# A change to a kernel

A Trainium2 kernel in raw Bass. Each change is traced through the code before it is run; then its result is given, and at the end why.

## The kernel

This version passes the check below. Parts that the changes do not touch are left out, as marked.

~~~python
import concourse.bass as bass
from concourse import mybir
from collections import namedtuple
from contextlib import ExitStack
F32 = mybir.dt.float32
BF16 = mybir.dt.bfloat16
I32 = mybir.dt.int32
F8 = mybir.dt.float8e4
ALU = mybir.AluOpType
ACT = mybir.ActivationFunctionType
AX = mybir.AxisListType
P = 128
G = 8
U = 4
# ... lines 15 to 18 left out
CHUNKS = 7
# ... lines 20 to 22 left out
RECORD = 35
# ... lines 24 to 27 left out
        self.tiles = self.groups * G
# ... lines 29 to 38 left out
        self.near_groups = self.near_tiles // G
# ... lines 40 to 75 left out
def build(nc, L, src_idx, dst_tiles, dst_groups, x_in, attr, l0_params, l1_params, l2_params,
          l3_params, l1_layers, l2_layers, out):
    D, H, DH = L.dim, L.heads, L.dim // L.heads
    B, NG, NT = L.blocks, L.groups, L.tiles
    ITER = NG // U
    NS, NEAR, FARG = L.strips, L.near_tiles, L.far_groups
    COLS = param_columns(D)
    ROW0 = D + H
    ACCW = D + H + 1
    ctx = ExitStack()
    with ctx:
# ... lines 87 to 101 left out
        ROWS = CHUNKS * SLOTS
        records = scratch("edge_records", (NS * P * ROWS, RECORD), F32)
# ... lines 104 to 111 left out
        ident = sb("ident", [P, P], F32)
# ... lines 113 to 117 left out
        assert B <= 256
# ... lines 119 to 129 left out
        pass_block = sb("pass_block", [1, NG], I32)
# ... lines 131 to 133 left out
        windows = sb("windows", [1, 1], I32)
# ... lines 135 to 144 left out
        stage = sb("stage", [P, B, ROW0], F32)
# ... lines 146 to 157 left out
        kept_row = x_inner_flat[:, B * 3 * H + 3 * NEAR:B * 3 * H + 4 * NEAR].bitcast(I32)
        assert 4 * B * H <= NT and 2 * NT <= B * D // 2 and B * 3 * H + 4 * NEAR <= B * D
# ... lines 160 to 163 left out
        idx_buf = sb("idx_buf", [P, U, G], I32)
        rows_space = sb("rows_buf", [P, U * G * 3 * D], BF16)
        rows_buf = rows_space[:, 0:2 * U * G * ROW0].bitcast(F32).rearrange("p (u g w) -> p u g w", u=U, g=G)
        far_rows = rows_space[:, :].rearrange("p (u g n) -> p u g n", u=U, g=G)
# ... lines 168 to 173 left out
        strip_block = sb("strip_block", [1, NS], I32)
# ... lines 175 to 177 left out
        slice_i = sb("slice_i", [1, 1], I32)
        slices = sb("slices", [1, 1], I32)
# ... lines 180 to 185 stand in the diff
        products_flat = onehot[:, 1, :, :].rearrange("p g e -> p (g e)")
        products = products_flat.rearrange("p (s t d) -> p s t d", s=2, t=G)
# ... lines 188 to 193 left out
        record_buf = [
# ... lines 195 to 226 left out
        rows_flat = rows_space[:, 0:2 * U * G * ROW0].bitcast(F32)
        node_x = rows_flat[:, 0:2 * C * D].rearrange("p (s b d) -> p s b d", s=2, d=D)
        node_t = rows_flat[:, 2 * C * D:4 * C * D].rearrange("p (s j n) -> p s j n", s=2, n=P)
        dst_i = tmp[:, :, :].rearrange("p b d -> p (b d)")[:, 0:NT].bitcast(I32)
        dst_part = x_inner[:, :, :].rearrange("p b d -> p (b d)")[:, 0:NT].bitcast(I32)
# ... lines 232 to 234 left out
        groups_i = stage_flat[0:GP, 0:GR * G * P].bitcast(I32).rearrange("p (r e) -> p r e", r=GR)
        groups_f = acc_flat[0:GP, 0:GR * G * P].rearrange("p (r e) -> p r e", r=GR)
        span = sb("span", [P, 4, max(GR, 2)], F32)
        span_i = sb("span_i", [P, 2, GR], I32)
        base_i = x_inner_flat[:, NT:NT + 3 * NG].bitcast(I32).rearrange("p (n g) -> p n g", n=3)
        span_row = x_inner_flat[:, NT + 3 * NG:NT + 6 * NG].rearrange("p (n g) -> p n g", n=3)
        banks = ps("banks", [P, 8, 512], F32)
        bank = [banks[:, n, :] for n in range(8)]
# ... lines 243 to 251 left out
        s_chunk_x = sem("s_chunk_x")
# ... lines 253 to 266 left out
        s_turn = sem("s_turn")
        s_idx = [sem(f"s_idx{u}") for u in range(U)]
        s_rows = [sem(f"s_rows{u}") for u in range(U)]
# ... lines 270 to 274 left out
        s_hid = sem("s_hid")
        s_act_hid = sem("s_act_hid")
# ... lines 277 to 279 left out
        s_split = sem("s_split")
# ... lines 281 to 290 left out
        s_logit = sem("s_logit")
# ... lines 292 to 326 left out
        with nc.Block() as block:
            @block.sync
            def _(sp):
                sp.dma_start(dst_i, dst_tiles).then_inc(s_load, 16)
                sp.dma_start(groups_i, dst_groups.rearrange("(p r) e -> p r e", r=GR)).then_inc(s_idx[0], 16)
                sp.dma_start(params0, l0_params).then_inc(s_idx[1], 16)
                sp.dma_start(x_outer[:, :, :], x_in.rearrange("(b p) d -> p b d", p=P)).then_inc(s_idx[1], 16)
# ... lines 334 to 339 left out
                sp.wait_ge(s_idx[1], 32)
# ... lines 341 to 370 left out
                def then(instruction):
                    d.add(instruction)
                    dve.wait_ge(s_dve, d.count)
# ... lines 374 to 397 left out
        edge_meta = tmp_flat[:, NT:NT + 3 * NEAR].rearrange("p (t n) -> p t n", n=3)
        edge_row = tmp_flat[:, NT + 3 * NEAR:NT + 4 * NEAR].bitcast(I32)
# ... lines 400 to 410 left out
        before = small[:, at:at + P]
# ... lines 412 to 430 left out
        with nc.Block() as block:
            @block.sync
            def _(sp):
                sp.dma_start(strip_edges, dst_groups[0:L.near_groups, :].rearrange("(s g) e -> s (g e)", s=NS)).then_inc(s_idx[2], 16)
                sp.dma_start(src_near.rearrange("p (g t) -> p g t", t=G),
                             src_idx[0:L.near_groups, :, :].rearrange("g p t -> p g t")).then_inc(s_idx[0], 16)
                sp.dma_start(next_near[0:P - 1, :], dst_tiles[1:P, 0:NEAR]).then_inc(s_idx[1], 16)
                sp.dma_start(next_near[P - 1:P, :], dst_tiles[0:1, 1:NEAR + 1]).then_inc(s_idx[1], 16)
# ... lines 439 to 445 left out
            def _(act):
                act.wait_ge(s_idx[2], 16)
                act.wait_ge(s_idx[0], 16)
                act.wait_ge(s_idx[1], 32)
# ... lines 450 to 480 left out
            def _(dve):
                d = Steps(s_dve)
                def then(instruction):
                    d.add(instruction)
                    dve.wait_ge(s_dve, d.count)
                def by_strip(t):
                    return t.rearrange("p (s t) -> p s t", t=W)
                dve.wait_ge(s_idx[2], 16)
# ... lines 489 to 493 left out
                dve.wait_ge(s_idx[0], 16)
# ... lines 495 to 497 left out
                dve.wait_ge(s_idx[1], 32)
# ... lines 499 to 515 left out
                then(dve.tensor_reduce(out=bad[:, 1:2], in_=strip_f[:, 2, :], op=ALU.max, axis=AX.X))
# ... lines 517 to 519 left out
                then(dve.tensor_copy(edge_meta[:, :, 1], work_i))
# ... lines 521 to 524 left out
                def cells(s):
# ... lines 526 to 528 left out
                    dve.tensor_reduce(out=in_lane[s % 2], in_=in_cell[s % 2][:, :, 1:W + 1], op=ALU.add,
                                      axis=AX.X).then_inc(s_hot, 1)
                def rank(s):
# ... lines 532 to 537 left out
                    then(dve.tensor_reduce(out=rank_f[:, s * W:(s + 1) * W], in_=ranks[s % 2].rearrange("p c t -> p t c"),
                                           op=ALU.add, axis=AX.X))
# ... lines 540 to 545 left out
                then(dve.tensor_reduce(out=bad[:, 2:3], in_=most, op=ALU.max, axis=AX.X))
# ... lines 547 to 561 left out
                then(dve.tensor_tensor(by_strip(edge_row), by_strip(place_f),
# ... lines 563 to 575 left out
                then(dve.tensor_copy(ident_bf[:, :], ident[:, :]))
# ... lines 577 to 579 left out
                then(dve.tensor_scalar(strip_low[:, :], strip_place[:, :], iota_p[:, :], gathered_near[:, :], ALU.is_le, ALU.mult))
                then(dve.tensor_scalar(strip_high[:, :], strip_place[:, :], iota_p[:, :], gathered_near[:, :], ALU.is_gt, ALU.mult))
# ... lines 582 to 587 stand in the diff
        pass_slices = nc.values_load(slices[0:1, 0:1], min_val=1, max_val=L.blocks_used * L.slices,
                                     skip_runtime_bounds_check_because="it is 1 or the number of blocks of every slice")
        pass_cell_slices = nc.values_load(cell_slices[0:1, 0:1], min_val=1, max_val=L.blocks_used * L.cell_slices,
                                          skip_runtime_bounds_check_because="it is 1 or the number of blocks of every slice")
        def each_group(engine, body):
            with engine.Fori(0, ITER - 1) as i:
                for u in range(U):
                    body(i * U + u, i, u, U)
            for u in range(U):
                body((ITER - 1) * U + u, ITER - 1, u, U - 1 - u)
        def of_group(t, g):
            return t[bass.ds(g, 1), :, :].rearrange("o p e -> (o p) e")
        def index_loads(sp, indices, after_rows=None, beside=None):
            for u in range(U):
                sp.dma_start(idx_buf[:, u, :], of_group(indices, u)).then_inc(s_idx[u], 16)
            def body(g, i, u, ahead):
                if beside:
                    beside(g, i, u)
                sp.wait_ge(s_rows[u], (i + 1) * (16 * G))
                if after_rows:
                    after_rows(g, i, u)
                if ahead >= U:
                    sp.dma_start(idx_buf[:, u, :], of_group(indices, g + U)).then_inc(s_idx[u], 16)
            each_group(sp, body)
        def gather(pool, source, slot_rows, wait_free):
            with pool.Fori(0, ITER) as i:
                for u in range(U):
                    pool.wait_ge(s_idx[u], (i + 1) * 16)
                    wait_free(pool, i * U + u, i, u)
                    pool.sem_inc(s_turn, 1)
                    for t in range(G):
                        pool.indirect_dma_start(
                            out=slot_rows(u, t), out_offset=None, in_=source,
                            in_offset=bass.IndirectOffsetOnAxis(ap=idx_buf[:, u, t:t + 1], axis=0),
                        ).then_inc(s_rows[u], 16)
# ... lines 623 to 649 left out
        def sum_group(pe, g, slot, rows, width, hot=None):
# ... lines 651 to 666 left out
        def open_slice(dve, iota_bank, far, keys, inside):
            d = Steps(s_dve)
            tiles = keys[:, 0:far * G]
# ... lines 670 to 699 left out
        def each_strip_pair(engine, body):
            with engine.Fori(0, (NS - 1) // 2) as i:
                for h in range(2):
                    body(i * 2 + h, i, h, True)
            body(NS - 1, (NS - 1) // 2, 0, False)
        def strip_pass(block):
            @block.sync
            def _(sp):
                first = sp.value_load(slice_i[0:1, 0:1], min_val=0, max_val=NG - FARG)
                sp.sem_inc(s_slice, 1)
                def far_indices(g, u):
                    sp.dma_start(idx_buf[:, u, :], of_group(src_idx, first + g)).then_inc(s_idx[u], 16)
# ... lines 712 to 715 left out
                def strip(s, i, h):
                    for k in range(CHUNKS):
                        sp.wait_ge(s_chunk_used, s * CHUNKS + (k + 1))
                        sp.sem_inc(s_turn, 1)
                        sp.dma_start(hot_words[:, k, :], strip_slice(s + 1, k)).then_inc(s_chunk[k], 16)
                with sp.Fori(0, (NS - 3) // 2) as i:
                    for h in range(2):
                        for n in range(2):
                            u = 2 * h + n
                            sp.wait_ge(s_rows[u], (i + 1) * (16 * G))
                            sp.sem_inc(s_turn, 1)
# ... lines 727 to 731 left out
            def _(pool):
                with pool.Fori(0, FARG // U) as i:
                    for u in range(U):
                        pool.wait_ge(s_idx[u], (i + 1) * 16)
                        pool.wait_ge(s_sum, i * U + (u + 1))
                        pool.sem_inc(s_turn, 1)
                        for t in range(G):
                            pool.indirect_dma_start(
                                out=far_rows[:, u, t, :], out_offset=None, in_=table3,
                                in_offset=bass.IndirectOffsetOnAxis(ap=idx_buf[:, u, t:t + 1], axis=0),
                            ).then_inc(s_rows[u], 16)
            @block.scalar
            def _(act):
                def strip(s, i, h, last):
                    for k in range(CHUNKS):
                        for q in range(OPS):
                            width = len(cells_of(k, q)) * 3 * D
                            act.wait_ge(s_cells, s * (CHUNKS * OPS) + (k * OPS + q + 1))
                            act.activation(cell_rows[:, q, 0:width], bank[q][:, 0:width], ACT.Copy).then_inc(s_cells_sb, 1)
                each_strip_pair(act, strip)
            @block.tensor
            def _(pe):
# ... lines 754 to 790 left out
                def strip(s, i, h, ahead):
                    for n in range(N):
                        if n + 3 < N:
                            expand(s, n + 3)
                        elif ahead:
                            expand(s + 1, n + 3 - N)
                        aggregate(s, n, h)
                        if ahead and n in (8, 21):
                            u = 2 * h + (n > 8)
                            far_group(i * U + u, i, u)
                each_strip_pair(pe, strip)
            @block.vector
            def _(dve):
# ... lines 804 to 837 left out
                def strip(s, i, h, ahead):
                    if ahead:
                        for n in range(2):
                            u = 2 * h + n
                            far_onehot(i * U + (u + 2), (u + 2) % U)
                            add_far(i * U + u, u)
                    add_strip(s, h)
# ... lines 845 to 883 left out
        def work(i, pos, tail=False):
# ... lines 885 to 895 left out
            if f is None:
                c = h * CHUNKS + k
                return Work(near=True, s=i * 2 + h, k=k, g=None, u=None, round=None, tiles=CELLS, slot=c % 2, attr=c % 2,
                            loads=i * CHUNKS + (c // 2 + 1), chunk=i * 2 * CHUNKS + c, **common)
            per = L.cell_turn
            return Work(near=False, s=None, k=None, g=i * per + f, u=f % U, round=i * (per // U) + (f // U + 1), tiles=G, slot=f % 2,
                        attr=2 + f % 2, loads=i * (per // 2) + (f // 2 + 1), chunk=None, **common)
        def hybrid_pass(block):
# ... lines 904 to 961 left out
            def _(pool):
                pool.iota(place_numbers, pattern=[[1, P], [0, G]], base=1, channel_multiplier=0,
                          allow_small_or_imprecise_dtypes=True).then_inc(s_pool, 1)
                with pool.Fori(0, HF // U) as i:
                    for u in range(U):
# ... lines 967 to 969 left out
                        for t in range(G):
                            pool.indirect_dma_start(
                                out=edge_rows[:, u, t, :], out_offset=None, in_=table,
                                in_offset=bass.IndirectOffsetOnAxis(ap=idx_buf[:, u, t:t + 1], axis=0),
# ... lines 974 to 1190 left out
        def max_pass(block):
            @block.sync
            def _(sp):
                def keep(g, i, u):
                    sp.dma_start(of_group(spill, g), rows_buf[:, u, :, :].rearrange("p t w -> p (t w)")).then_inc(s_spill[u], 16)
# ... lines 1196 to 1198 left out
            def _(pool):
                gather(pool, table0, lambda u, t: rows_buf[:, u, t, :],
                       lambda e, g, i, u: e.wait_ge(s_split, g * 5 + 5))
            @block.scalar
            def _(act):
                act.sem_inc(s_tr_sb, 2)
                def body(g, i, u, ahead):
                    act.wait_ge(s_tr, g + 3)
                    act.wait_ge(s_bc, g * 4 + (4 * U - 4))
                    act.activation(parts_t[:, u % 2, :], transposed_bank(u % 2), ACT.Copy).then_inc(s_tr_sb, 1)
                each_group(act, body)
            @block.vector
            def _(dve):
                dve.sem_inc(s_acc, 4)
                dve.sem_inc(s_red, 2)
                dve.sem_inc(s_split, 5 * U)
                open_windows(dve, 6)
                def split(g, i, u, n):
# ... lines 1217 to 1219 left out
                    if n == 0:
                        dve.wait_ge(s_rows[u], (i + 1) * (16 * G))
                        dve.wait_ge(s_tr, g + 1)
                        ins = dve.tensor_copy(part(0), a_src)
                    else:
                        dve.wait_ge(s_split, g * 5 + (5 * U + n))
# ... lines 1226 to 1233 left out
                    ins.then_inc(s_split, 1)
                def masks(g, slot):
                    make_onehot(dve, g, not_hot[:, slot, :, :], 6, ALU.not_equal)
                def pair_maxima(g):
                    for k in range(4):
                        dve.wait_ge(s_bc, g * 4 + (4 * U + k + 1))
                        dve.tensor_reduce(
                            out=red[:, 2 * k:2 * k + 2, :],
                            in_=banks[:, 2 * (k % 2):2 * (k % 2) + 2, :].rearrange("p b (h e) -> p b h e", h=H),
                            op=ALU.max, axis=AX.X).then_inc(s_red, 1)
                def take_maximum(g, b, n):
                    if n == 0:
                        dve.wait_ge(s_red, g * 4 + 6)
                        dve.wait_ge(s_acc, g * 2 + 4)
                        dve.tensor_reduce(out=red1[:, :], in_=red[:, :, :].rearrange("p g h -> p h g"),
                                          op=ALU.max, axis=AX.X).then_inc(s_group, 1)
# ... lines 1250 to 1262 left out
                def body(g, i, u, ahead):
                    if ahead >= 2:
                        masks(g + 2, u % 2)
                    b = block_of_group(dve, g)
                    for n in range(5):
                        if n < 3:
                            take_maximum(g, b, n)
                        if ahead >= 2:
                            split(g + 2, i + (u + 2) // U, (u + 2) % U, n)
                    if ahead >= 1:
                        pair_maxima(g + 1)
# ... lines 1274 to 1276 left out
            def _(pe):
                pe.sem_inc(s_bc, 4 * U)
                pe.sem_inc(s_tr, 2)
                def transpose_parts(g, slot):
                    pe.wait_ge(s_split, g * 5 + (5 * U + 5))
# ... lines 1282 to 1302 left out
                def body(g, i, u, ahead):
                    if ahead >= 1:
# ... lines 1305 to 1312 stand in the diff
                with engine.Fori(0, THIRDS) as i:
                    for u in range(U):
# ... lines 1315 to 1317 left out
                with engine.Fori(THIRDS, ITER - 1) as i:
                    for u in range(U):
                        body(i * U + u, i, u, U)
                for u in range(U):
                    body((ITER - 1) * U + u, ITER - 1, u, U - 1 - u)
            @block.sync
            def _(sp):
                def body(g, i, u, ahead):
                    sp.wait_ge(s_msg, g + 1)
                    sp.dma_start(rows_buf[:, u, :, :].rearrange("p t w -> p (t w)"), of_group(spill, g)).then_inc(s_attr[u], 16)
                def record(n, slot, used):
                    sp.wait_ge(s_tr, n + 1)
                    sp.dma_start(attr_buf[:, slot, :, :].rearrange("p a e -> p (a e)"), of_group(attr, n)).then_inc(s_spill[slot], 16)
                each_group_beside(sp, body, record)
            @block.gpsimd
            def _(pool):
                def record(n, slot):
                    pool.wait_ge(s_tr_sb, n + 2)
                    pool.wait_ge(s_split, n * 2 + 2)
                    pool.sem_inc(s_turn, 1)
                    for t in range(G):
                        pool.indirect_dma_start(
                            out=records, out_offset=bass.IndirectOffsetOnAxis(ap=idx_buf[:, slot, t:t + 1], axis=0),
                            in_=record_buf[slot][:, t, :], in_offset=None).then_inc(s_rows[slot], 16)
                for n in range(2):
                    record(n, n + 1)
                with pool.Fori(0, THIRDS) as i:
                    for k in range(3):
                        record(i * 3 + (k + 2), k)
                for slot in range(3):
                    pool.wait_ge(s_rows[slot], (THIRDS + (slot > 0)) * 16 * G)
            @block.scalar
            def _(act):
                act.sem_inc(s_hot_t_sb, 2)
                act.sem_inc(s_tr_sb, 1)
                def copy_hot(g, slot):
                    act.wait_ge(s_hot_t, g + 3)
                    act.wait_ge(s_dst, g + 1)
                    act.activation(onehots_t[:, slot, :, :].rearrange("p t e -> p (t e)"),
                                   bank[slot].bitcast(BF16), ACT.Copy).then_inc(s_hot_t_sb, 1)
                def weights(g, slot):
                    act.wait_ge(s_logit, g * 5 + 15)
# ... lines 1360 to 1365 left out
                def body(g, i, u, ahead):
                    if ahead >= 3:
                        copy_hot(g + 3, (u + 3) % 2)
                    if ahead >= 2:
                        weights(g + 2, u % 2)
                def record(n, slot, used):
                    act.wait_ge(s_tr, n + 4)
                    if used is not None:
                        act.wait_ge(s_rows[slot], used * (16 * G))
                    act.activation(record_buf[slot][:, :, 0:32], bank[5][:, 0:2 * P].rearrange("p (t n) -> p t n", n=32),
                                   ACT.Copy).then_inc(s_tr_sb, 1)
                each_group_beside(act, body, record)
            @block.vector
            def _(dve):
                dve.sem_inc(s_acc, 4)
                dve.sem_inc(s_msg, U)
                dve.sem_inc(s_logit, 10)
# ... lines 1383 to 1392 left out
                def logits(g, i, u, n):
# ... lines 1394 to 1398 left out
                    else:
                        dve.wait_ge(s_logit, g * 5 + (10 + n))
# ... lines 1401 to 1410 left out
                    ins.then_inc(s_logit, 1)
# ... lines 1412 to 1428 left out
                def body(g, i, u, ahead):
                    if ahead >= 3:
                        make_onehot(dve, g + 3, onehots[:, (u + 3) % U, :, :], 4)
                        b_ahead = block_of_group(dve, g + 3)
                    b = block_of_group(dve, g)
                    if ahead >= 1:
                        messages(g + 1, (u + 1) % U)
                    next_i, next_u = i + (u + 2) // U, (u + 2) % U
                    for n in range(5):
                        if ahead >= 2:
                            logits(g + 2, next_i, next_u, n)
                        if n in (0, 2) and ahead >= 3:
                            window_rows(g + 3, (u + 3) % 2, b_ahead, n // 2)
                        if n in (1, 3):
                            add_side(dve, g, b, u % 2, ACCW, n // 2)
                def record(n, slot, used):
                    if used is not None:
                        dve.wait_ge(s_rows[slot], used * (16 * G))
                    dve.tensor_copy(record_buf[slot][:, :, 32:35], kept_meta[:, bass.ds(n * G, G), :]).then_inc(s_split, 1)
                    dve.tensor_copy(idx_buf[:, slot, :], kept_row[:, bass.ds(n * G, G)]).then_inc(s_split, 1)
# ... lines 1449 to 1451 left out
            def _(pe):
# ... lines 1453 to 1463 left out
                def destinations(g, slot):
                    pe.wait_ge(s_hot_t_sb, g + 3)
                    pe.wait_ge(s_window, g * 2 + 2)
                    pe.wait_ge(s_logit, g * 5 + 1)
# ... lines 1468 to 1478 left out
                def body(g, i, u, ahead):
                    if ahead >= 3:
                        transpose_hot(g + 3, (u + 3) % 2, onehots[:, (u + 3) % U, :, :])
                    if ahead >= 1:
                        sums(g + 1, (u + 1) % U)
                    if ahead >= 3:
                        destinations(g + 3, (u + 3) % 2)
# ... lines 1486 to 1498 left out
                def body(i):
                    if summed:
                        pool.wait_ge(s_ln_sum, i * 2 + 2)
                    for slot in range(2):
                        c = i * 2 + slot
                        pool.wait_ge(s_chunk_t, c + 1)
                        pool.sem_inc(s_turn, 1)
                        pool.tensor_copy(node_x[:, slot, :, :], x[:, bass.ds(c * C, C), :]).then_inc(s_chunk_x, 1)
# ... lines 1507 to 1517 left out
        def copy_transposed(act, c, slot, s_used, function=ACT.Copy):
# ... lines 1519 to 1529 left out
                def body(i):
                    for slot in range(2):
                        transpose_chunk(pe, i * 2 + slot, slot)
                    for slot in range(2):
                        c = i * 2 + slot
                        pe.wait_ge(s_chunk_tc, c + 3)
                        pe.wait_ge(s_chunk_o, c + 1)
                        for j in range(C // 2):
                            ins = pe.matmul(bank[4 + slot][:, j * 2 * D:(j + 1) * 2 * D], node_t[:, slot, j, :],
                                            w, start=True, stop=True)
                        ins.then_inc(s_chunk_m, 1)
# ... lines 1541 to 1543 left out
            def body(i):
                for slot in range(2):
                    copy_transposed(act, i * 2 + slot, slot, s_chunk_m, function)
# ... lines 1547 to 1549 left out
            def body(i):
                for slot in range(2):
                    c = i * 2 + slot
                    dve.wait_ge(s_chunk_m, c + 3)
                    op(to[:, bass.ds(c * C, C), 0:D], bank[4 + slot][:, 0:C * D].rearrange("p (b d) -> p b d", d=D),
                       bass.ds(c * C, C)).then_inc(s_chunk_o, 1)
# ... lines 1556 to 1559 left out
        def layer_norm(dve, then, n, x, to, gamma=None, beta=None, signal=None, before=0):
# ... lines 1561 to 1579 left out
        def layer_norm_root(act, n, before=0):
# ... lines 1581 to 1587 left out
            def then(instruction):
                d.add(instruction)
                dve.wait_ge(s_dve, d.count)
            return then
        def split_copies(act, x):
            act.wait_ge(s_ready, 1)
            for q in PIECES:
                act.activation(table_parts[:, q, 0:D], x[:, q, 0:D], ACT.Copy).then_inc(s_part, 1)
            for k, q in enumerate(PIECES):
                act.wait_ge(s_part_rest, k + 1)
                act.activation(table_parts[:, q, D:2 * D], tmp[:, q, :], ACT.Copy).then_inc(s_part, 1)
# ... lines 1599 to 1611 left out
        def first_window(dve, then, far=FARG):
# ... lines 1613 to 1620 left out
        def pipelined(engine, *steps):
            last = max(lag for lag, step in steps)
# ... lines 1623 to 1634 left out
        def store_spans(sp, to, source, takes=1):
# ... lines 1636 to 1645 left out
        with nc.Block() as block:
# ... lines 1647 to 1656 left out
            def _(dve):
                then = chain(dve)
                take_products(dve, stage, lambda o, i, b: dve.tensor_copy(o, i))
                for name, to in (("att_src", stage[:, :, D:D + H]), ("att_dst", dst_rows[:, :, 0:H])):
                    then(dve.tensor_tensor(tmp[:, :, :], whole(stage), over_blocks(COLS["l0"](params0, name)), ALU.mult))
                    then(dve.tensor_reduce(out=to, in_=tmp[:, :, :].rearrange("p b (h c) -> p b h c", h=H),
                                           op=ALU.add, axis=AX.X))
# ... lines 1664 to 1728 left out
        is_dst = acc_flat[:, at:2 * at].bitcast(BF16).rearrange("p (s c j) -> p s c j", s=2, j=CELLS)
        at *= 2
# ... lines 1731 to 1736 stand in the diff
            @block.sync
            def _(sp):
# ... lines 1739 to 1747 stand in the diff
                        sp.wait_ge(s_dst, s * CHUNKS + (k + 3))
                        sp.sem_inc(s_turn, 1)
                        to, of = store_chunk(s, k)
                        sp.dma_start(to, of).then_inc(s_chunk[k], 16)
                        sp.wait_ge(s_tr_sb, s * CHUNKS + (k + 3))
# ... lines 1753 to 1769 stand in the diff
                    sp.wait_ge(s_spill[side], (NS * CHUNKS + 1 - side) // 2 * 16)
            @block.gpsimd
            def _(pool):
                pool.iota(cell_numbers, pattern=[[1, 2 * P], [0, CELLS]], base=0, channel_multiplier=0,
                          allow_small_or_imprecise_dtypes=True).then_inc(s_pool, 1)
                def keys(s, u, loads):
                    meta = [strip_records[:, u, :, 0:CELLS, 32 + n] for n in range(2)]
                    pool.wait_ge(s_attr[u], loads * 16)
                    pool.sem_inc(s_turn, 1)
                    pool.wait_ge(s_group, s * 2)
                    pool.sem_inc(s_turn, 1)
# ... lines 1781 to 1783 left out
                    pool.sem_inc(s_turn, 1)
                    pool.tensor_scalar(cell_keys[:, u, 2, :, :], upper, float(UPPER_ONE - LOWER_ONE), float(LOWER_ONE), ALU.mult, ALU.add)
                    pool.tensor_scalar(upper, upper, -float(P), None, ALU.mult).then_inc(s_window, 1)
# ... lines 1787 to 1809 stand in the diff
                    dve.sem_inc(s_turn, 1)
                    for k in range(CHUNKS):
                        dve.wait_ge(s_dst, s * CHUNKS + (k + 1))
                        dve.sem_inc(s_turn, 1)
# ... lines 1814 to 1816 left out
                        dve.wait_ge(s_chunk[k], s * 16)
                        dve.sem_inc(s_turn, 1)
# ... lines 1819 to 1824 stand in the diff
                        ins = dve.scalar_tensor_tensor(out=to, in0=strip_records[:, u, half, SLOTS - 1, 34:35], scalar=side[:, bass.ds(s, 1)],
                                                       in1=to, op0=ALU.mult, op1=ALU.add)
                        ins.then_inc(s_mult, 1)
                        dve.tensor_tensor(own_share[:, n, bass.ds(s, 1)], strip_records[:, u, half, SLOTS - 1, 34:35], side[:, bass.ds(s, 1)],
# ... lines 1829 to 1841 stand in the diff
                            pe.wait_ge(s_hot_t_sb, s * (2 * CHUNKS) + (2 * k + part + 1))
                            for n, j in enumerate(tiles):
                                for side in range(2):
                                    ins = pe.transpose(bank[part].bitcast(BF16)[:, (2 * n + side) * P:(2 * n + side + 1) * P],
                                                       src_hot[:, k, side * P:(side + 1) * P, j], ident_bf[:, :])
                            ins.then_inc(s_bc, 1)
                        pe.wait_ge(s_chunk_x, s * CHUNKS + (k + 1))
                        pe.wait_ge(s_tr_sb, s * CHUNKS + (k + 1))
# ... lines 1850 to 1856 stand in the diff
                def attributes(s, i, u, k):
                    side = (u + k) % 2
# ... lines 1859 to 1865 stand in the diff
                            act.wait_ge(s_bc, s * (2 * CHUNKS) + (2 * CHUNKS + 2 * k + part + 1))
                            act.wait_ge(s_chunk[k], s * 16)
                            act.sem_inc(s_turn, 1)
# ... lines 1869 to 1875 stand in the diff
        with nc.Block() as block:
            project(block, x_outer, COLS["l1"](params, "W"))
            @block.sync
            def _(sp):
                sp.dma_start(params1, of_group(l1_params, 0)).then_inc(s_load, 16)
# ... lines 1881 to 1914 left out
        with nc.Fori(1, l1_layers) as layer:
            run_windows(strip_pass, pass_slices)
            with nc.Block() as block:
                project(block, x_inner, COLS["l1"](params, "W"), summed=True)
                @block.sync
                def _(sp):
                    sp.wait_ge(s_dve, 1)
                    sp.dma_start(params1, of_group(l1_params, layer)).then_inc(s_load, 16)
# ... lines 1923 to 1938 left out
        with nc.Block() as block:
            project(block, x_inner, COLS["l1"](params, "W"), summed=True)
            @block.sync
            def _(sp):
                sp.wait_ge(s_dve, 1)
                sp.dma_start(params1, of_group(l1_params, l1_layers)).then_inc(s_load, 16)
# ... lines 1945 to 1974 left out
        with nc.Block() as block:
            @block.sync
            def _(sp):
                sp.dma_start(params[:, :], of_group(l2_params, 0)).then_inc(s_load, 16)
# ... lines 1979 to 1984 left out
                def body(i):
                    for slot in range(2):
                        copy_transposed(act, i * 2 + slot, slot, s_chunk_h)
                    for slot in range(2):
                        c = i * 2 + slot
                        act.wait_ge(s_chunk_h, c + 3)
                        act.wait_ge(s_chunk_m, c + 1)
                        act.activation(hidden[:, slot, :], bank[2 + slot], ACT.Identity, bias=p2("b1")).then_inc(s_chunk_b, 1)
# ... lines 1993 to 2001 left out
                def body(i):
                    for slot in range(2):
                        transpose_chunk(pe, i * 2 + slot, slot)
                    for slot in range(2):
                        c = i * 2 + slot
                        pe.wait_ge(s_chunk_tc, c + 3)
                        pe.wait_ge(s_chunk_b, c + 1)
                        for n in range(C):
                            ins = pe.matmul(bank[2 + slot][:, n * P:(n + 1) * P], p2("W1")[:, n % 2 * P:(n % 2 + 1) * P],
                                            node_t[:, slot, n // 2, :], start=True, stop=True)
                        ins.then_inc(s_chunk_h, 1)
                    for slot in range(2):
                        c = i * 2 + slot
                        pe.wait_ge(s_chunk_l, c + 1)
                        pe.wait_ge(s_chunk_o, c + 1)
                        for n in range(C):
                            ins = pe.matmul(bank[6 + slot][:, n * D:(n + 1) * D],
                                            hidden[:, slot, n * P:(n + 1) * P], p2("W2"), start=True, stop=True)
                        ins.then_inc(s_chunk_m, 1)
# ... lines 2021 to 2026 left out
                def body(i):
                    for slot in range(2):
                        c = i * 2 + slot
                        dve.wait_ge(s_chunk_b, c + 3)
                        dve.scalar_tensor_tensor(
                            out=hidden[:, slot, :], in0=hidden[:, slot, :], scalar=0.1,
                            in1=hidden[:, slot, :], op0=ALU.mult, op1=ALU.max).then_inc(s_chunk_l, 1)
                    for slot in range(2):
                        c = i * 2 + slot
                        dve.wait_ge(s_chunk_m, c + 3)
                        dve.tensor_tensor(
                            stage[:, bass.ds(c * C, C), 0:D], bank[6 + slot][:, 0:C * D].rearrange("p (b d) -> p b d", d=D),
                            over_blocks(p2("b2"), D, C), ALU.add).then_inc(s_chunk_o, 1)
# ... lines 2040 to 2106 left out
                def then(instruction):
                    d.add(instruction)
                    dve.wait_ge(s_dve, d.count)
# ... lines 2110 to 2163 left out
                def transpose(j):
                    pe.wait_ge(s_chunk_x, j + 1)
                    pe.wait_ge(s_chunk_tc, j + 1)
                    for n in range(S // 2):
                        ins = pe.transpose(bank[0][:, n * P:(n + 1) * P],
                                           span_x[:, 2 * n:2 * n + 2, :].rearrange("p b d -> p (b d)"), ident[:, :])
                    ins.then_inc(s_chunk_t, 1)
# ... lines 2171 to 2233 left out
        with nc.Block() as block:
            p3 = lambda name: COLS["l3"](params3, name)
            LAST = L.nodes // P
# ... lines 2237 to 2302 left out
def kernel(x, src, dst, edge_attr_32, **w):
# ... lines 2304 to 2306 left out
    x, attr = np.asarray(x), np.asarray(edge_attr_32)
# ... lines 2308 to 2311 left out
    L = Layout(nodes, edges, dim, heads, edge_dim)
# ... lines 2313 to 2367 left out
~~~

## The check

Each version is built for the chip and then run in the instruction-level simulator with its race detector on. The run must end, and the outputs must be finite and agree with the reference within bounds. A version can fail by a data race, a semaphore race, a deadlock, NaN or inf, wrong values, a read of memory that it has not written, or a refusal by the build. The simulator fills memory that was never written with NaN and refuses most reads of bytes that still belong to an earlier tile.

## Change 1, to the kernel above

~~~diff
--- before.py
+++ after.py
@@ -180,6 +180,13 @@
         cell_slices = sb("cell_slices", [1, 1], I32)
         group_at = sb("group_at", [P, L.cell_far], F32)
         assert L.cell_far >= FARG
+        LATE = 27
+        LATE_FROM = L.near_groups - LATE
+        late_at = U * G * ROW0
+        late_meta = rows_space[:, 2 * late_at:2 * late_at + 6 * LATE * G].bitcast(F32).rearrange("p (t n) -> p t n", n=3)
+        late_row = rows_space[:, 2 * late_at + 6 * LATE * G:2 * late_at + 8 * LATE * G].bitcast(I32)
+        late_attr = rows_space[:, 0:8 * P].bitcast(F32).rearrange("p (s a e) -> p s a e", s=2, a=G // 4)
+        assert 2 * late_at + 8 * LATE * G <= U * G * 3 * D
         edge_rows = rows_space[:, 0:2 * U * G * D].bitcast(F32).rearrange("p (u g d) -> p u g d", u=U, g=G)
         group_key = rows_space[:, 2 * U * G * D:2 * U * G * D + L.cell_far * G]
         place_numbers = rows_space[:, 2 * U * G * D + L.cell_far * G:2 * U * G * D + L.cell_far * G + P * G].rearrange("p (e g) -> p e g", g=G)
@@ -582,6 +589,8 @@
                 then(dve.tensor_scalar(strip_mid[:, :], strip_place[:, :], 0.0, gathered_near[:, :], ALU.mult, ALU.add))
                 then(dve.tensor_copy(kept_meta, edge_meta))
                 then(dve.tensor_copy(kept_row, edge_row))
+                then(dve.tensor_copy(late_meta, edge_meta[:, LATE_FROM * G:, :]))
+                then(dve.tensor_copy(late_row, edge_row[:, LATE_FROM * G:]))
         stage_end()
         pass_windows = nc.values_load(windows[0:1, 0:1], min_val=1, max_val=L.blocks_used,
                                       skip_runtime_bounds_check_because="it is 1 or the number of blocks")
@@ -1305,8 +1314,8 @@
                         spread(g + 1, (u + 1) % 2, lambda: transpose_parts(g + 2, u % 2) if ahead >= 2 else None)
                 each_group(pe, body)
         def attention_pass(block):
-            THIRDS = (L.near_groups - 2) // 3
-            assert THIRDS * 3 + 2 == L.near_groups and THIRDS < ITER - 1
+            THIRDS = (LATE_FROM - 2) // 3
+            assert THIRDS * 3 + 2 == LATE_FROM and THIRDS < ITER - 1
             def each_group_beside(engine, body, record):
                 for n in range(2):
                     record(n, n + 1, None)
@@ -1731,6 +1740,18 @@
         cell_keys = acc_flat[:, at:at + 3 * NC].bitcast(BF16).rearrange("p (u n k j) -> p u n k j", u=2, n=3, k=CHUNKS)
         upper = acc_flat[:, at + 3 * NC:at + 4 * NC].rearrange("p (k j) -> p k j", k=CHUNKS)
         LOWER_ONE, UPPER_ONE = 0x0038, 0x3800
+        def each_strip(engine, body):
+            FULL, LAST = (LATE - 3) // 2, NS - 1
+            with engine.Fori(0, FULL) as i:
+                for u in range(2):
+                    body(i * 2 + u, i, u, True, True, True, True)
+            for s in range(2 * FULL, LATE + 1):
+                body(s, s // 2, s % 2, True, s < LATE, s + 1 < LATE, s + 3 < LATE)
+            with engine.Fori((LATE + 1) // 2, (LAST - 2) // 2) as i:
+                for u in range(2):
+                    body(i * 2 + u, i, u, True, False, False, False)
+            for s in range(LAST - 2, NS):
+                body(s, s // 2, s % 2, s < LAST, False, False, False)
         with nc.Block() as block:
             def store_chunk(s, k):
                 return strip_slice(s, k), hot_words[:, k, :]
@@ -1739,9 +1760,15 @@
                 def load(s, u):
                     sp.dma_start(strip_records[:, u, :, :, :].rearrange("p k j n -> p (k j n)"),
                                  records[bass.ds(s * (P * ROWS), P * ROWS), :].rearrange("(p c) n -> p (c n)", p=P)).then_inc(s_attr[u], 16)
+                def late_attributes(n, slot):
+                    sp.dma_start(late_attr[:, slot, :, :].rearrange("p a e -> p (a e)"), of_group(attr, n + LATE_FROM)).then_inc(s_idx[slot], 16)
                 load(0, 0)
+                late_attributes(0, 0)
+                late_attributes(1, 1)
                 load(1, 1)
-                def strip(s, i, u, more):
+                sp.wait_ge(s_hid, 1)
+                late_attributes(2, 0)
+                def strip(s, i, u, ahead, scatters, prepares, loads):
                     for k in range(CHUNKS):
                         sp.wait_ge(s_hot_t_sb, s * (2 * CHUNKS) + (2 * k + 4))
                         sp.sem_inc(s_turn, 1)
@@ -1753,17 +1780,25 @@
                         sp.sem_inc(s_turn, 1)
                         sp.dma_start(cell_attr[bass.ds(s, 1), :, k * 2 * P:(k + 1) * 2 * P].rearrange("o p e -> (o p) e"),
                                      attr_buf[:, (u + k) % 2, :, :].rearrange("p a e -> p (a e)")).then_inc(s_spill[(u + k) % 2], 16)
-                    if more:
-                        sp.wait_ge(s_chunk_x, s * CHUNKS + CHUNKS)
+                        if k == 4 and loads:
+                            sp.wait_ge(s_hid, s + 2)
+                            sp.sem_inc(s_turn, 1)
+                            late_attributes(s + 3, 1 - u)
+                    if isinstance(s, int) and s + 2 >= NS:
+                        return
+                    sp.wait_ge(s_chunk_x, s * CHUNKS + CHUNKS)
+                    sp.sem_inc(s_turn, 1)
+                    if scatters and prepares:
+                        sp.wait_ge(s_act_hid, s + 2)
                         sp.sem_inc(s_turn, 1)
-                        sp.wait_ge(s_logit, s + 1)
-                        load(s + 2, u)
-                with sp.Fori(0, (NS - 3) // 2) as i:
-                    for u in range(2):
-                        strip(i * 2 + u, i, u, True)
-                strip(NS - 3, (NS - 3) // 2, 0, True)
-                strip(NS - 2, (NS - 3) // 2, 1, False)
-                strip(NS - 1, (NS - 1) // 2, 0, False)
+                    elif scatters:
+                        sp.wait_ge(s_act_hid, LATE)
+                    else:
+                        for slot in range(2):
+                            sp.wait_ge(s_rows[slot], (LATE + 1 - slot) // 2 * 16 * G)
+                    sp.wait_ge(s_logit, s + 1)
+                    load(s + 2, u)
+                each_strip(sp, strip)
                 for k in range(CHUNKS):
                     sp.wait_ge(s_chunk[k], 16 * NS)
                 for side in range(2):
@@ -1787,23 +1822,42 @@
                     pool.wait_ge(s_window, s + 1)
                     pool.sem_inc(s_turn, 1)
                     pool.tensor_tensor(cell_keys[:, u, 1, :, :], meta[1], upper, ALU.add).then_inc(s_group, 1)
-                def strip(s, i, u, last):
+                def scatter(slot, tiles):
+                    for t in tiles:
+                        pool.indirect_dma_start(
+                            out=records, out_offset=bass.IndirectOffsetOnAxis(ap=idx_buf[:, slot, t:t + 1], axis=0),
+                            in_=record_buf[slot][:, t, :], in_offset=None).then_inc(s_rows[slot], 16)
+                def strip(s, i, u, ahead, scatters, prepares, loads):
                     for k in range(CHUNKS):
                         pool.wait_ge(s_tr, s * CHUNKS + (k + 1))
                         pool.sem_inc(s_turn, 1)
                         pool.tensor_copy(attr_buf[:, 2 + (u + k) % 2, :, :].rearrange("p a (t n) -> p (a t) n", n=32),
                                          strip_records[:, u, k, :, 0:32]).then_inc(s_chunk_x, 1)
-                        if k == 3 and last:
+                        if k == 3 and ahead:
                             keys(s + 1, 1 - u, i + (1 + u))
+                        if scatters:
+                            if k == 0:
+                                pool.wait_ge(s_act_hid, s + 1)
+                                pool.sem_inc(s_turn, 1)
+                                pool.wait_ge(s_split, s * 2 + 2)
+                                pool.sem_inc(s_turn, 1)
+                            scatter(u, range(k, G if k == CHUNKS - 1 else k + 1))
                 keys(0, 0, 1)
-                each_strip_pair(pool, strip)
+                each_strip(pool, strip)
             @block.vector
             def _(dve):
                 dve.wait_ge(s_pool, 1)
                 dve.sem_inc(s_dst, 2)
                 def over_cells(u, n, k, count):
                     return cell_keys[:, u, n, k, :].unsqueeze(1).broadcast_to([P, count, CELLS])
-                def strip(s, i, u, last):
+                def prepare(n, slot, rounds):
+                    if not isinstance(rounds, int) or rounds > 0:
+                        dve.wait_ge(s_rows[slot], rounds * (16 * G))
+                        dve.sem_inc(s_turn, 1)
+                    dve.tensor_copy(record_buf[slot][:, :, 32:35], late_meta[:, bass.ds(n * G, G), :]).then_inc(s_split, 1)
+                    dve.tensor_copy(idx_buf[:, slot, :], late_row[:, bass.ds(n * G, G)]).then_inc(s_split, 1)
+                prepare(0, 0, 0)
+                def strip(s, i, u, ahead, scatters, prepares, loads):
                     dve.wait_ge(s_group, s * 2 + 2)
                     dve.sem_inc(s_turn, 1)
                     dve.wait_ge(s_attr[u], (i + 1) * 16)
@@ -1819,6 +1873,8 @@
                         dve.wait_ge(s_left, s * CHUNKS + (k + 1))
                         dve.sem_inc(s_turn, 1)
                         dve.tensor_tensor(dst_words[:, k, :, :], is_dst[:, (u + k) % 2, :, :], over_cells(u, 2, k, P), ALU.mult).then_inc(s_dst, 1)
+                        if k == 3 and prepares:
+                            prepare(s + 1, 1 - u, i + u)
                     b = dve.value_load(strip_block[0:1, bass.ds(s, 1)], min_val=0, max_val=L.blocks_used - 1)
                     for n, (half, side) in enumerate(((0, strip_low), (1, strip_mid), (0, strip_high))):
                         to = own[:, bass.ds(b + n, 1)]
@@ -1829,13 +1885,23 @@
                                           ALU.mult).then_inc(s_mult, 1)
                     dve.wait_ge(s_mult, s * 6 + 6)
                     dve.sem_inc(s_logit, 1)
-                each_strip_pair(dve, strip)
+                each_strip(dve, strip)
             @block.tensor
             def _(pe):
                 pe.sem_inc(s_hot_t_sb, 2)
                 pe.sem_inc(s_bc, 2 * CHUNKS)
                 pe.sem_inc(s_tr, 2)
-                def strip(s, i, u, last):
+                def prepare(n, slot, landed):
+                    pe.wait_ge(s_idx[slot], landed * 16)
+                    pe.sem_inc(s_turn, 1)
+                    if not isinstance(n, int) or n > 0:
+                        pe.wait_ge(s_act_hid, n)
+                        pe.sem_inc(s_turn, 1)
+                    for a in range(2):
+                        ins = pe.transpose(bank[5][:, a * P:(a + 1) * P], late_attr[:, slot, a, :], ident[:, :])
+                    ins.then_inc(s_hid, 1)
+                prepare(0, 0, 1)
+                def strip(s, i, u, ahead, scatters, prepares, loads):
                     for k in range(CHUNKS):
                         pe.wait_ge(s_hot, s * CHUNKS + (k + 1))
                         for part, tiles in enumerate((range(0, 4), range(4, 7))):
@@ -1850,7 +1916,9 @@
                         for a in range(2):
                             ins = pe.transpose(bank[2 + (u + k) % 2][:, a * P:(a + 1) * P], attr_buf[:, 2 + (u + k) % 2, a, :], ident[:, :])
                         ins.then_inc(s_tr, 1)
-                each_strip_pair(pe, strip)
+                        if k == 1 and prepares:
+                            prepare(s + 1, 1 - u, i + (1 + u))
+                each_strip(pe, strip)
             @block.scalar
             def _(act):
                 act.sem_inc(s_tr_sb, 2)
@@ -1859,7 +1927,16 @@
                     act.wait_ge(s_tr, s * CHUNKS + (k + 3))
                     act.wait_ge(s_spill[side], i * (16 * CHUNKS) + (u * CHUNKS + k) // 2 * 16)
                     act.activation(attr_buf[:, side, :, :].rearrange("p a e -> p (a e)"), bank[2 + side][:, 0:2 * P], ACT.Copy).then_inc(s_tr_sb, 1)
-                def strip(s, i, u, last):
+                def prepare(n, slot, rounds):
+                    act.wait_ge(s_hid, n + 1)
+                    act.sem_inc(s_turn, 1)
+                    if not isinstance(rounds, int) or rounds > 0:
+                        act.wait_ge(s_rows[slot], rounds * (16 * G))
+                        act.sem_inc(s_turn, 1)
+                    act.activation(record_buf[slot][:, :, 0:32], bank[5][:, 0:2 * P].rearrange("p (t n) -> p t n", n=32),
+                                   ACT.Copy).then_inc(s_act_hid, 1)
+                prepare(0, 0, 0)
+                def strip(s, i, u, ahead, scatters, prepares, loads):
                     for k in range(CHUNKS):
                         for part, tiles in enumerate((slice(0, 4), slice(4, 7))):
                             n = tiles.stop - tiles.start
@@ -1869,7 +1946,9 @@
                             act.activation(src_cells[:, k, tiles, :], bank[part].bitcast(BF16)[:, 0:n * 2 * P].rearrange("p (j c) -> p j c", j=n),
                                            ACT.Copy, saturate=False).then_inc(s_hot_t_sb, 1)
                         attributes(s, i, u, k)
-                each_strip_pair(act, strip)
+                        if k == 2 and prepares:
+                            prepare(s + 1, 1 - u, i + u)
+                each_strip(act, strip)
         stage_end()
         def convolution_rows(o, i, b):
             return nc.vector.tensor_tensor(o, i, over_row(dinv[:, b], D, C), ALU.mult)
~~~

### Trace

1. The diff, hunk by hunk.
 - Lines 180+: `LATE = 27`, `LATE_FROM`, and three views of `rows_space`: `late_meta`, `late_row`, `late_attr`.
 - Lines 582+: two vector copies fill `late_meta` and `late_row`.
 - `attention_pass`: `THIRDS` is formed from `LATE_FROM`, so 27 groups are no longer scattered there.
 - Before the cell block: `each_strip` replaces `each_strip_pair` and passes four flags.
 - Sync: attribute loads on `s_idx[0..1]`, and new waits on `s_hid`, `s_act_hid`, `s_rows`.
 - Pool: `scatter` into `records` on `s_rows[0..1]`.
 - Vector: `prepare` writes `record_buf[slot][..,32:35]` and `idx_buf`, on `s_split`.
 - Tensor: `prepare` transposes into `bank[5]`, on `s_hid`.
 - Scalar: `prepare` copies `bank[5]` to `record_buf[..,0:32]`, on `s_act_hid`.

2. Views. `late_at` = 32·ROW0, so `late_meta` starts at bf16 element 64·ROW0. That is exactly where `rows_buf` and `rows_flat` end (`2 * U * G * ROW0`). With LATE·G = 216, `late_meta` takes 1296 elements and `late_row` 432. The new assert needs 64(D+H)+1728 <= 96D. D = 64 and H = 4 fit: 4352+1728 = 6080 <= 6144. `late_attr` takes 8·128 = 1024 elements, which is 2·2·128 fp32. No new allocation is made.

3. Do the late copies survive until the cell block? `max_pass` and `attention_pass` use `rows_buf`, which lies below the late region. `node_x` and `node_t` are cut from `rows_flat`, also below. `far_rows`, `edge_rows` and `group_key` do reach the region, but they belong to strip and hybrid passes, whose printed use comes in later layers. The copies read `edge_meta` and `edge_row`, the same sources as `kept_meta` and `kept_row`, through `then`, which waits. Other tenants of `rows_space` in left-out lines are not visible.

4. `attention_pass`. The assert held for `near_groups`, and 27 is a multiple of 3, so `THIRDS * 3 + 2 == LATE_FROM` holds with THIRDS smaller by 9. Final pool waits: slot 0 gets THIRDS rounds, slots 1 and 2 get THIRDS+1. Groups 0 and 1 use slots 1 and 2, so the counts match. Groups 0 to LATE_FROM-1 are scattered here, LATE_FROM onwards later.

5. `each_strip`. FULL = 12. The first loop covers s = 0..23 with all flags true, and s+3 = 26 < 27 at its end. The unrolled part covers 24..27: s=24 and 25 scatter and prepare (25, 26), s=26 scatters only, s=27 does nothing late. The next loop starts at i = 14, s = 28, and runs to LAST-3; the tail is LAST-2..NS-1. NS is odd, so every strip appears once provided NS >= 33. Is NS large enough for a nonempty loop? NS is left out. The printed asserts `4 * B * H <= NT and 2 * NT <= B * D // 2` give NT = 16B for those sizes. If strips hold five groups and B is 128, NS = 37 satisfies the residue and the THIRDS bound (52 < 63). The loop then runs i = 14..17. This is consistent, though not proved by a printed line.

6. Attribute loads. Groups 0 and 1 go to slots 0 and 1. Group 2 goes to slot 0 after `s_hid >= 1`, so group 0 is transposed. Strip s loads s+3 into slot 1-u after `s_hid >= s+2`, so group s+1, the previous holder, has been transposed. The tensor engine waits `s_idx[slot] >= (i+1+u)*16`: s=0 gives group 1, count 16; s=1 gives group 2, slot 0, count 32; s=25 gives group 26, slot 0, count 14·16. Each slot has one load in flight, so partial DMA increments cannot satisfy a wait early. The Trainium skill warns about exactly that sharing, and the `s_hid` wait closes it.

7. `bank[5]`. Tensor writes group n after `s_act_hid >= n`, meaning group n-1 was copied out. Scalar reads after `s_hid >= n+1`. At s=0 the transpose of group 1 waits for 1. The printed accesses in this block use banks 0/1 through `part` and 2/3 for attributes, so no collision is seen. The transposes are fp32 into fp32 with fp32 `ident`; 256 columns fit one bank.

8. `record_buf` and `idx_buf` reuse. Group n = s+1 has n//2 = i+u previous scatters in its slot. Both scalar and vector wait `rounds * 128` on `s_rows[slot]`. n=1: 0; n=2: 128 (group 0's eight DMAs); n=26: 13·128. Scalar writes columns 0:32 and vector 32:35, which are disjoint. Pool waits `s_act_hid >= s+1` and `s_split >= 2s+2` before strip s's scatter. Could a later scatter in the same slot meet an earlier wait? It needs the vector's own split increments made after that wait, so no. The ranges issue t=0..5 one at a time, then 6 and 7: eight DMAs.

9. Does a load of `records` race a scatter? Sync at the end of strip s loads s+2 after `s_act_hid >= s+2`. Scalar's preparation of s+1 itself waited for scatter s-1 to land, so everything up to s-1 is ordered ahead of the load. Scatter s may still fly. It writes group LATE_FROM+s. With five groups per strip and NS=37, LATE_FROM = 158, so scatter 0 writes strip 31 while strips 0..2 are being read. Scatter 26 writes strip 36 while 28 is loaded. Even NS=31 gives strip 25 for scatter 0, loaded at s=23 with scatters 0..22 landed. For s=26, `s_act_hid >= 27` proves scatter 25; from s=27, waits of 14·128 and 13·128 prove all. Rows are disjoint if `edge_row` stays within its strip, as `by_strip` suggests. Would a whole-tensor treatment of indirect writes flag this? `attention_pass` keeps several unordered scatters into `records` in flight and passes the detector, which points to real addresses for write pairs; a read beside a write is not shown there.

10. Deadlock. Vector at strip s, k=3 and scalar at k=2 need scatter s-1, whose last part follows pool's k=6 of strip s-1. That needs only tensor's `s_tr` of strip s-1, already supplied from work of s-1. For s = 2..27, pool's `keys(s)` needs load(s), issued after strip s-2 once `s_act_hid >= s`, made at scalar's strip s-2. Sync's `s_hid >= s+2` at k=4 comes from tensor's k=1 of the same strip, whose load was issued at strip s-2. Every edge points to earlier work.

11. Prologue and tail types. At s=0 in the loop `rounds` is a register expression, so the wait is >= 0, harmless. Prologue integers skip it. Sync returns for s+2 >= NS, so only NS-2 and NS-1 skip, as before. Stale counts from the previous stage would break all of this; `stage_end()` precedes later blocks, its body left out. Whether `record_buf` shares bytes with `hot_words`, `src_hot` or `strip_records` is also left out.

12. Weighing. Slots, counts, flags and order agree on first, middle and last trips. The riskiest access is the load of late strips of `records` beside scatters; `sp.wait_ge(s_act_hid, LATE)` and the later `s_rows` waits close it. Residual risk lies in unseen overlaps of `record_buf` and `rows_space`. The forecast is a pass.

Verdict before the run: it passes the check (chance of passing: 72 in 100).

### Result

The version passed the check. It also gave the right result on a Trainium2 chip.

## Why change 1 passed

A near version deadlocked:

~~~text
DeadlockException: Deadlock detected!
simulate(): machine quiescent with 6 timeline(s) still parked — deadlock:
  Core 0: PE waits for SP, SP waits for ACT, ACT waits for PE.
  The program has branches, so an instruction said to be still to come may never run.
  Core 0: PE is stuck at I-8844 (EventSemaphore, just before kernel.py:1899): s_idx0 (Sem125) is 16 and must be >= 32. SP I-5568 (DMACopy, kernel.py:1764) would add 16, but comes 29 instructions after I-5501, where SP is stuck; 20 more instructions would add to it.
[cut]
~~~

From that version to this one:

~~~diff
--- before.py
+++ after.py
@@ -1767,4 +1767,6 @@
                 late_attributes(1, 1)
                 load(1, 1)
+                sp.wait_ge(s_hid, 1)
+                late_attributes(2, 0)
                 def strip(s, i, u, ahead, scatters, prepares, loads):
                     for k in range(CHUNKS):
~~~

The easiest place to break was the supply of attribute loads for the tensor engine. Strip `s` prepares group `s + 1` at `k == 1` under `pe.wait_ge(s_idx[slot], landed * 16)`, while the sync queue in strip `s` fetches group `s + 3`. The strip loop therefore first fetches group 3, so groups 0, 1 and 2 must come from the prologue. Slot 0 may be refilled only after group 0 is transposed, which `sp.wait_ge(s_hid, 1)` ensures before `late_attributes(2, 0)`.

The near version lacks those two lines. In strip 1 (`i` = 0, `u` = 1) the tensor engine prepares group 2 and needs `s_idx[0]` at 2·16 = 32, but only group 0's load has added 16. The message says this: `s_idx0` "is 16 and must be >= 32".

The next load into slot 0 would be group 4, at `k == 4` of strip 1. It stands behind the sync queue's waits for scalar work, and scalar waits for the tensor engine: the reported cycle PE, SP, ACT. The exact SP and ACT waits are not named; likely they are the per-chunk ones of strip 1. The rule comes from the code and the message: the increment a wait needs must not stand behind that wait. With both lines present, slot 0 has its second load before strip 1.

The trace in hindsight. The forecast was right. Step 6 decided it: group 2, slot 0, count 32, one load in flight per slot.
False:
- Step 3, "`edge_rows` and `group_key` do reach the region": `edge_rows` ends at element 64·D, below the late start 64·ROW0.
- Step 5, "i = 14..17": for NS = 37 the loop is `Fori(14, 17)`, i = 14..16.
- Step 9, "`s_act_hid >= 27` proves scatter 25": `prepare(26)` waits 13 rounds of slot 0, proving scatter 24.
- Step 10, "whose load was issued at strip s-2": for s = 0 and 1 it is the prologue; "needs only tensor's `s_tr`": pool also waits on `s_act_hid`, `s_split` and the waits in `keys`.

Steps 3, 5, 9 and 11 leaned on left-out lines or assumed sizes. The pass and the chip result settle their overlap and ordering doubts for this configuration.

To carry over. When a change adds a slot-reusing prefetch of distance three to a loop, list which items the prologue must load, and match each of a consumer's semaphore targets per slot, not just the first, to a load issued before anything that depends on that consumer.
